# A change to a kernel

A Trainium2 kernel in raw Bass. Each change is traced through the code before it is run; then its result is given, and at the end why.

## The inputs

From the reference program:

~~~python
kernel_name = 'mk_conv_preact_d2_conv_nchw128_r2_3a5c0e'
~~~

The reference program's inputs, by name, type and shape:

~~~text
x: float32 [8, 64, 80, 80]
L0_conv_w_off: float32 [18, 64, 3, 3]
L0_conv_b_off: float32 [18]
L0_conv_w_conv: float32 [64, 64, 3, 3]
L0_conv_b_conv: float32 [64]
L1_conv_gamma: float32 [64]
L1_conv_beta: float32 [64]
L1_conv_w1: float32 [128, 64]
L1_conv_b1: float32 [128]
L1_conv_w2: float32 [64, 128]
L1_conv_b2: float32 [64]
~~~

## The kernel

This version passes the check below. Parts that the changes do not touch are left out, as marked.

~~~python
import itertools
from contextlib import ExitStack
import numpy as np
import concourse.bass as bass
from concourse import mybir
F32 = mybir.dt.float32
BF16 = mybir.dt.bfloat16
F16 = mybir.dt.float16
I32 = mybir.dt.int32
ALU = mybir.AluOpType
ACT = mybir.ActivationFunctionType
AX = mybir.AxisListType
N_IMG, C, H, W = 8, 64, 80, 80
PAIRS = N_IMG // 2
PX = H * W
P = 2 * C
TAPS = 9
GEN = 9
HID = 2 * C
WP = W + 2
HP = H + 2
BAND = 8
BANDS = H // BAND
LAST = PAIRS * BANDS
BPX = BAND * W
TILES = BPX // 128
NT = BANDS * TILES
ROWS = 4
CPX = ROWS * W
CHUNKS = H // ROWS
EPS = 1e-5
ENTRY = 2 * C
IMG_ENTRIES = W + PX
X0 = W + 1
SEG = 16
SPR = W // SEG
SLOTS = P // SEG
NSEG = H * SPR
AHEAD = 64
MAGIC = 12582912.0
STAT = 400
PIECES = 4
PIECE = PX // PIECES
PART = 4
LN_SHIFT = 2.0 ** 30
XBUFS = PAIRS
RING = 3
HALF_NT = NT // 2
ZRING = 3
_COLS = {}
# ... lines 51 to 56 left out
N_CONST = _n
def constants():
# ... lines 59 to 63 left out
    put("group", 0.5 * (k[:, None] // 2 == k[None, :] // 2))
    sel = np.zeros((P, 3, 4))
    for j in range(4):
        for dy in range(3):
            for part in (0, C):
                sel[part + PART * (3 * j + dy):part + PART * (3 * j + dy) + 3, dy, j] = 1.0
    sel = sel.reshape(P, 12)
    put("selz", sel)
    line = np.linspace(-1.0, 1.0, H, dtype=np.float32)
    pixel = np.arange(NT)[None, :] * P + k[:, None]
    put("grid", np.stack([line[pixel // W], line[pixel % W]], -1).reshape(P, NT * 2))
    blk = np.zeros((P, 32))
    blk[k, k // C] = 1.0
    put("blk", blk)
    code = np.random.RandomState(7).randint(1, 1 << 16, C)
    for name, part in (("hash_hi", code // 256 * 256), ("hash_lo", code % 256)):
        m = np.zeros((P, 32))
        m[k, k // C] = np.tile(part, 2)
        put(name, m)
    h = np.arange(H)
    put("tri", (h[:, None] < h[None, :]) * 1.0)
    put("pair", (h[:, None] == h[None, :]) * 1.0 + (h[:, None] + 1 == h[None, :]))
    put("iota", np.tile(np.arange(NSEG), (P, 1)))
    first = h[:, None] * W + np.arange(SPR) * SEG
    put("place", np.stack([first, 0 * first, first, first % W], 2).reshape(H, -1))
    q = np.arange(PAIRS)
    put("entry", np.stack([q * PX, q, 0 * q, 0 * q]))
    put("one", np.ones((P, 1)))
    put("order", h[:, None] * SPR + np.arange(SPR))
    j = np.arange(GEN)
    put("lower", np.tile((j[None, :] < j[:, None]).reshape(1, -1) * 1.0, (P, 1)))
    return c
class Chain:
    def __init__(self, eng, sem):
        self.eng, self.sem, self.n = eng, sem, 0
    def link(self, ins):
        ins.then_inc(self.sem, 1)
        self.n += 1
        self.eng.wait_ge(self.sem, self.n)
A_LEAD, D_LAG = 12, 14
NORM_IN_SLOT = {-2: 1, BANDS - 3: 2, 2 * BANDS - 3: 3}
STATS_SLOT = {-8: (1, 0, 3), -7: (1, 3, 6), -6: (1, 6, 10), -5: (1, 10, 12), -4: (1, 12, 14), -3: (1, 14, 16), 3: (2, 0, 4), 4: (2, 4, 8), 5: (2, 8, 12), 6: (2, 12, 16), 13: (3, 0, 4), 14: (3, 4, 8), 15: (3, 8, 12), 16: (3, 12, 16)}
LOAD_SLOT = {2: 1, 3: BANDS}
FIRST_SLOT, END_SLOT = -14, 66
NORM_STEPS = ((12, 13), (22, 23), (32, 33), (41, 42))
MAPS_STEPS = ((24, 25, 26, 27, 28, 29), (34, 35, 36, 37, 38, 39), (44, 45, 46, 47, 48, 49), (55, 57, 58, 60, 63, 64))
SPECIAL_STEPS = ((30, 31, 31, 32, 33, 33, 34), (41, 42, 42, 44, 45, 45, 46), (50, 51, 52, 54, 55, 56, 63))
TAIL = 26
FFN_SLOT = {40: 26, 43: 27, 44: 28, 46: 29, 48: 30, 49: 31, 52: 32, 55: 33, 56: 34, 57: 35, 59: 36, 62: 37, 63: 38, 64: 39}
LIST = 2560
ACT_STORES = 4
SHIFTS = [3 + 3 * (b % ZRING == 0 and b > 0) + 3 * (b % ZRING == ZRING - 1) + (b == 0) + (b == BANDS - 1) for b in range(BANDS)]
WHOLE = 2 * BANDS
ZFULL = 3000
SPREAD_SLOT = -4
LATE_STEPS = (-13, -12, -11, -10, -9)
TWO_BUFFERS = BANDS + 2
Z_OWN = 14
def shifts_before(i, u):
    return sum(SHIFTS[k % BANDS] if k >= WHOLE else 3 for k in range(Z_OWN, i) if k % 2 == u)
def table_bands(s):
    i = s + A_LEAD
    if s in (-2, -1):
        return (BANDS, BANDS + 1) if s == -1 else ()
    return (i,) if 0 <= i < LAST else ()
def offset_bands(s):
    i = s + A_LEAD - 2
    if s < 3:
        return {-2: (7, 8), -1: (9,), 0: (), 1: (10,), 2: (11, 12)}.get(s, (i - 1,) if i > 0 else ())
    return (i,) if i < LAST else ()
def pair_at(steps, s, step=0):
    return next((q for q, slots in enumerate(steps) if slots[step] == s), None)
def sums_bands(s):
    return (s - D_LAG,) if D_LAG <= s < D_LAG + LAST else ()
def difference_bands(s):
    i = s + 1 - D_LAG
    if s < LAST - 1:
        return (i,) if i >= 0 else ()
    return tuple(k for k in ((i, i + 1) if s == LAST - 1 else (i + 1,)) if k < LAST)
def ffn_bands(s):
    if s < LAST:
        return sums_bands(s)
    return (FFN_SLOT[s],) if s in FFN_SLOT else ()
def inside_all(i):
    return i if 0 <= i < LAST else None
def program(nc, x_d, x_rows_d, w_off_d, b_off_d, w_conv_d, b_conv_d, gamma_d, beta_d, w1_d, b1_d, w2_d, b2_d, const_d, tables, sums, kmap_d, list_i_d, list_f_d, out_d):
    with ExitStack() as ctx:
        def sb(name, shape, dt=F32):
            return ctx.enter_context(nc.sbuf_tensor(name, shape, dt))
        def sem(name):
            return ctx.enter_context(nc.semaphore(name))
        cst = sb("cst", [P, N_CONST])
        def const(name, rows=P):
            a, b = _COLS[name]
            return cst[0:rows, a:b]
        off_lhs = sb("off_lhs", [P, P])
        selz_h = sb("selz_h", [P, 12], F16)
        b_off_raw = sb("b_off_raw", [P, 2 * TAPS])
        conv_lhs = sb("conv_lhs", [P, 2, TAPS, C], F16)
        conv_scale = sb("conv_scale", [P, 4])
        ident_h = sb("ident_h", [P, P], F16)
        w1_dup = sb("w1_dup", [P, HID])
        w1_gain = sb("w1_gain", [P, 2, HID])
        w2_lhs = sb("w2_lhs", [HID, C])
        vec = sb("vec", [P, 8])
        b_conv, gamma, beta, b1, b2, b_both = (vec[:, k:k + 1] for k in range(6))
        grid_b = const("grid").rearrange("p (t o) -> p t o", o=2)
        hash_lhs = sb("hash_lhs", [P, 2, 32], BF16)
        blk_bf = sb("blk_bf", [P, 32], BF16)
        x_all = sb("x_all", [P, X0 + PAIRS * PX + 2 * W])
        xb = [x_all[:, q * PX:(q + 1) * PX + X0 + 2 * W] for q in range(PAIRS)]
        g_band = sb("g_band", [P, BPX])
        d_band = sb("d_band", [P, 2, BPX])
        m_band = sb("m_band", [96, BPX])
        e_band = sb("e_band", [P, 2, BPX])
        hid = sb("hid", [P, 2, 2, CPX])
        tok = sb("tok", [P, 2, TILES, 2, C])
        zband = sb("zband", [P, 2, BAND, WP], F16)
        zmoved = sb("zmoved", [P, (ZRING * BAND + 2) * W], F16)
        zeros_h = sb("zeros_h", [P, W], F16)
        zero_rows = sb("zero_rows", [W, C])
        gat = sb("gat", [P, 2, TILES, 2, 2 * ENTRY])
# ... lines 186 to 209 left out
        svs = sb("svs", [P, 2, 28])
        svr = sb("svr", [P, PAIRS, 4])
        cur = sb("cur", [P, 4])
        sa = sb("sa", [P, 24])
# ... lines 214 to 300 left out
        ps = ctx.enter_context(nc.psum_tensor("ps", [P, 8, 512], F32))
        flat = ps[:, :, :].rearrange("p b n -> p (b n)")
        TURN, CONV, TWO, FFN, SMALL = 0, 2, 4, 6, 7
# ... lines 304 to 345 left out
        def _(sp):
# ... lines 347 to 385 left out
            def shift_taps(i):
# ... lines 387 to 409 left out
                if b == BANDS - 1:
                    sp.dma_start(zmoved[0:P - 16, (at + BAND) * W:(at + BAND + 1) * W], zeros_h[0:P - 16, :]).then_inc(z_shift[u], 16)
            def store_sums(i):
                q, b = divmod(i, BANDS)
                sp.wait_ge(m_sb, AHEAD + 2 * i + 2)
                if b == 0 and q:
                    sp.wait_ge(maps_in, 16 * 4 * q)
                for k in (2, 1, 0):
                    sp.dma_start(sums[k][:, b * BPX:(b + 1) * BPX], sums_of(i)[32 * k:32 * k + 2, :]).then_inc(m_out[i % 2], 16)
# ... lines 419 to 450 left out
            def store_special(q):
                sp.wait_ge(r_done, AHEAD + q + 1)
                for u in range(2):
                    sp.wait_ge(y_out[u], AHEAD + 16 * pair_rows(q, u))
                for slot in range(SLOTS):
                    at = sp.value_load(lst[0:1, slot:slot + 1], min_val=0, max_val=PAIRS * PX - SEG)
                    sp.dma_start(out_d[:, bass.ds(at, SEG)], y_sp[:, slot * SEG:(slot + 1) * SEG]).then_inc(y_fix, 16)
# ... lines 458 to 483 left out
            def map_steps(s):
                q = pair_at(MAPS_STEPS, s)
                if q is not None:
                    load_maps(q)
                q = pair_at(MAPS_STEPS, s, 3)
                if q is not None:
                    store_counts(q)
                q = pair_at(MAPS_STEPS, s, 5)
                if q is not None:
                    load_counts(q)
                    store_list(q)
            for s in range(FIRST_SLOT, LAST):
                a = table_bands(s)
                if s == BANDS - A_LEAD:
                    zero_rows_out()
                if s == 1:
                    for k in range(BANDS):
                        sp.wait_ge(z_first_in[k], 16 * 3)
                if s == BANDS:
                    sp.wait_ge(ready, 3)
                    sp.wait_ge(off_ps, AHEAD + WHOLE)
                for q, first in LOAD_SLOT.items():
                    if first <= s < first + PIECES:
                        if q == 2 and s == first + 2:
                            for k in range(BANDS, Z_OWN):
                                sp.wait_ge(z_first_in[k], 16 * 3)
                        load_x_piece(q, s - first)
                map_steps(s)
                if a and a[0] >= WHOLE and a[0] % BANDS == 1:
                    shift_taps(a[0] - 1)
                for i in a:
                    if i >= BANDS:
                        store_tokens(i)
                for m in sums_bands(s):
                    store_sums(m)
                    store_y(m)
                for i in a:
                    if i < WHOLE or i % BANDS > 0:
                        shift_taps(i)
                if pair_at(SPECIAL_STEPS, s, 6) is not None:
                    store_special(pair_at(SPECIAL_STEPS, s, 6))
            for s in range(LAST, END_SLOT):
                if s > LAST:
                    for i in sums_bands(s - 1):
                        store_sums(i)
                map_steps(s)
                if s > LAST:
                    for i in ffn_bands(s - 1):
                        store_y(i)
                if pair_at(SPECIAL_STEPS, s, 6) is not None:
                    store_special(pair_at(SPECIAL_STEPS, s, 6))
            all_lists()
        @block.gpsimd
        def _(pool):
            for counter in (d_ok, z_ps, t_ps, wtok_ok, z_sb, z_high, tok_ok, w_sb, w_ps, x1_ok, m_ps, m_sb, feat_ok, h_sb, f_ps, y_ok, e_ok,
                            r_done, conv_ps, off_ps, *tok_out, *m_out, *z_shift, *y_out, *y_tail):
                pool.sem_inc(counter, AHEAD)
            nc.gpsimd.memset(zero_rows[:, :], 0.0).then_inc(pool_zero, 1)
            nc.gpsimd.memset(zeros_h[:, :], 0.0).then_inc(pool_zero, 1)
            nc.gpsimd.memset(zband[:], 0.0).then_inc(pool_zero, 1)
            nc.gpsimd.memset(z_first[:, :, :, 0:WP:WP - 1].rearrange("p b h w -> p (b h) w"), 0.0).then_inc(pool_zero, 1)
            nc.gpsimd.memset(zfull, 0.0).then_inc(pool_zero, 1)
            nc.gpsimd.memset(zmoved[:, :], 0.0).then_inc(pool_zero, 1)
            nc.gpsimd.memset(wring[:], 0.0).then_inc(pool_zero, 1)
            nc.gpsimd.memset(patch[:], 0.0).then_inc(pool_zero, 1)
            nc.gpsimd.memset(x_all[:, 0:X0], 0.0).then_inc(pool_zero, 1)
            nc.gpsimd.memset(x_all[:, X0 + PAIRS * PX:], 0.0).then_inc(pool_zero, 1)
            for k in range(PIECES):
                pool.dma_start(xb[1][:, X0 + k * PIECE:X0 + (k + 1) * PIECE], x_d[1][:, k * PIECE:(k + 1) * PIECE]).then_inc(x_in[1][k], 16)
            own = Chain(pool, pool_own)
            def downsample(i):
                q, b = divmod(i, BANDS)
                pool.wait_ge(x1_ok, AHEAD + i + 1)
                pool.wait_ge(d_ok, AHEAD + i - BANDS + 2)
                img = band_of(xb[q], b).rearrange("p (n b) -> p n b", b=2)
                own.link(nc.gpsimd.tensor_tensor(hsum[:, :], img[:, :, 0], img[:, :, 1], ALU.add))
                hs = hsum[:, :].rearrange("p (h a w) -> p h a w", a=2, w=W // 2)
                rows = xd[:, b * (BAND // 2) + 1:(b + 1) * (BAND // 2) + 1, :]
                own.link(nc.gpsimd.tensor_tensor(rows[:, :, 1:41], hs[:, :, 0, :], hs[:, :, 1, :], ALU.add))
                ins = nc.gpsimd.tensor_copy(rows[:, :, 0:42:41], rows[:, :, 1:41:39])
                if b == 0:
                    own.link(ins)
                    ins = nc.gpsimd.tensor_copy(xd[:, 0, :], xd[:, 1, :])
                if b == BANDS - 1:
                    own.link(ins)
                    ins = nc.gpsimd.tensor_copy(xd[:, 41, :], xd[:, 40, :])
                ins.then_inc(xd_ok, 1)
            def downsamples(s):
                for i in difference_bands(s):
                    if i % BANDS == 0:
                        downsample(i)
                    if i % BANDS < BANDS - 1:
                        downsample(i + 1)
            for n in range(LAST):
# ... lines 578 to 590 left out
                downsamples(n)
            for s in range(LAST, END_SLOT):
                downsamples(s)
        @block.scalar
        def _(act):
# ... lines 596 to 643 left out
            def high_part(n):
                u = n % 2
                act.wait_ge(corners_ok, n + 1)
                act.wait_ge(w_ps, AHEAD + n)
                nc.scalar.activation(wsplit[:, :, :, 0, :].rearrange("p t i c -> p (t i) c"),
                                     gat[:, u].rearrange("p t i (k c) -> p (t i) k c", k=2)[:, :, 0, 0:C],
                                     ACT.Copy).then_inc(high_ok, 1)
            def to_ring(n):
# ... lines 652 to 661 left out
                nc.scalar.activation(wring[:, :, at:at + BAND, 1:1 + W], image, ACT.Copy).then_inc(w_sb, 1)
            def features(i):
                q, b = divmod(i, BANDS)
                u, sv = i % 2, svs[:, q % 2]
                src = band_of(xb[q], b)
                act.wait_ge(norm_b, q + 1)
                act.wait_ge(x1_ok, AHEAD + i + 1)
                act.wait_ge(m_ps, AHEAD + 2 * (i - 1 if i > TAIL else i))
                s_out, q_out = features_of(i)
                nc.scalar.activation(s_out, src, ACT.Sign, bias=sv[:, 8:9], scale=sv[:, 7:8])
                nc.scalar.activation(q_out, src, ACT.Square, bias=sv[:, 8:9], scale=sv[:, 7:8])
                act.wait_ge(d_ok, AHEAD + i + 1)
                nc.scalar.activation(difference_of(i), difference_of(i), ACT.Abs, scale=sv[:, 7:8]).then_inc(feat_ok, 1)
            def pixel_sums(i, k):
                act.wait_ge(m_ps, AHEAD + 2 * i + k + 1)
                if k == 0 and i > 0:
                    act.wait_ge(m_out[(i - 1) % 2], AHEAD + 16 * 3 * ((i - 1) // 2 + 1))
                nc.scalar.activation(m_band[:, k * CPX:(k + 1) * CPX], ps[0:96, SMALL, 0:CPX], ACT.Copy).then_inc(m_sb, 1)
            def tail_sums(i):
                bank = CONV
                act.wait_ge(m_ps, AHEAD + 2 * i + 2)
                if i == TAIL + 1:
                    for u in range(2):
                        act.wait_ge(tok_out[u], AHEAD + 16 * 4 * ((LAST - BANDS) // 2))
                else:
                    act.wait_ge(m_out[i % 2], AHEAD + 16 * 3 * (i // 2))
                nc.scalar.activation(sums_of(i).rearrange("p (k n) -> p k n", k=2), ps[0:96, bank:bank + 2, 0:CPX], ACT.Copy).then_inc(m_sb, 2)
            def relu(i, k):
                q = i // BANDS
                act.wait_ge(bias_ok, q + 1)
                act.wait_ge(h_ps, 2 * i + k + 1)
                act.wait_ge(f_ps, AHEAD + 2 * i + k - 1)
                for im in range(2):
                    ins = nc.scalar.activation(hid[:, k, im, :], ps[:, hidden_bank(i, k) + im, 0:CPX], ACT.Relu, bias=b1_gain[:, q % 2, im:im + 1])
                ins.then_inc(h_sb, 1)
# ... lines 697 to 722 left out
            def norm_seeds(batch):
                act.wait_ge(r_dve, batch * 6 + 3)
                nc.scalar.activation(rn[:, 1], rn[:, 0], ACT.Ln, scale=LN_SHIFT).then_inc(ln_r, 1)
                act.wait_ge(ln_r, batch + 1)
                nc.scalar.activation(rn[:, 2], rn[:, 1], ACT.Exp, scale=-0.5).then_inc(r_act, 1)
# ... lines 728 to 730 left out
            def relu_special(batch):
                act.wait_ge(r_pe, batch * 4 + 3)
                for im in range(2):
                    ins = nc.scalar.activation(hid_sp[:, im, :], ps[:, TURN + im, 0:P], ACT.Relu, bias=b1)
                ins.then_inc(r_act, 1)
            def first_patches(q):
# ... lines 737 to 739 left out
                at = [act.value_load(lst[0:1, slot:slot + 1], min_val=0, max_val=PAIRS * PX - SEG) for slot in range(SLOTS)]
                patches(q, at, svr[:, q, 0:1], svr[:, q, 1:2])
                copies(at)
            def all_special():
                act.wait_ge(lst_ok, PAIRS)
                rounds = act.value_load(runs[0:1, 0:1], min_val=1, max_val=NSEG // SLOTS * PAIRS)
                with act.Fori(0, rounds) as i:
                    batch = i + (PAIRS - 1)
                    squares(batch)
                    act.wait_ge(list_in, 16)
                    at = [act.value_load(lists[0:1, 0, bass.ds(i * SLOTS + slot, 1)], min_val=0, max_val=PAIRS * PX - SEG)
                          for slot in range(ACT_STORES)]
                    q = act.value_load(lists[0:1, 1, bass.ds((i + 1) * SLOTS, 1)], min_val=0, max_val=PAIRS - 1)
                    after = [act.value_load(lists[0:1, 0, bass.ds((i + 1) * SLOTS + slot, 1)], min_val=0, max_val=PAIRS * PX - SEG)
                             for slot in range(SLOTS)]
                    norm_seeds(batch)
                    exponents(batch)
                    relu_special(batch)
                    act.wait_ge(r_dve, batch * 6 + 6)
                    act.wait_ge(lst_ok, PAIRS)
                    nc.scalar.activation(cur[:, 0:3], svr[:, bass.ds(q, 1), 0:3].rearrange("p a b -> p (a b)"), ACT.Copy).then_inc(cur_ok, 1)
                    act.wait_ge(cur_ok, i + 2)
                    act.wait_ge(lst_ok, PAIRS)
                    patches(batch + 1, after, cur[:, 0:1], cur[:, 1:2])
                    for k in range(LAST - 4, LAST):
                        stored, count = y_stored(k)
                        act.wait_ge(stored, AHEAD + 16 * (count + 1))
                    act.wait_ge(r_done, i + (AHEAD + PAIRS))
                    act.wait_ge(lst_ok, PAIRS)
                    for slot in range(ACT_STORES):
                        act.dma_start(out_d[:, bass.ds(at[slot], SEG)], y_sp[:, slot * SEG:(slot + 1) * SEG]).then_inc(y_fix, 16)
                    copies(after)
            def seed(q, k):
                sv = svs[:, q % 2]
                a, b = ((4, 6), (11, 12))[k]
                rsqrt_seed(sv[:, a:a + 1], sv[:, 5:6], sv[:, b:b + 1], ln_in, ln_out, 2 * q + k + 1)
            def special_squares(s):
                q = pair_at(SPECIAL_STEPS, s)
                if q is not None:
                    act.wait_ge(list_out, 16 * 2 * (q + 2))
                    squares(q)
            rsqrt_seed(sa[:, 4:5], sa[:, 5:6], sa[:, 6:7], ln_in_a, ln_out_a, 1)
            for s in range(FIRST_SLOT, LAST):
                n, a, a1 = inside_all(s), table_bands(s), table_bands(s + 1)
                norm, norm_in = pair_at(NORM_STEPS, s), NORM_IN_SLOT.get(s)
                for m in sums_bands(s):
                    relu(m, 0)
                    pixel_sums(m, 0)
                special_squares(s)
                if pair_at(SPECIAL_STEPS, s, 1) is not None:
                    norm_seeds(pair_at(SPECIAL_STEPS, s, 1))
                if n is not None:
                    high_part(n)
                for m in sums_bands(s):
                    relu(m, 1)
                if pair_at(SPECIAL_STEPS, s, 4) is not None:
                    relu_special(pair_at(SPECIAL_STEPS, s, 4))
                for i in a1:
                    if i < BANDS:
                        normalised(i)
                for i in a:
                    if i >= BANDS:
                        tokens(i)
                    elif i > 0:
                        shift_tap(i - 1)
                if s == SPREAD_SLOT:
                    spread_scales()
                if s == BANDS - A_LEAD:
                    shift_tap(BANDS - 1)
                    shifts_times_sums(0)
                for m in sums_bands(s):
                    pixel_sums(m, 1)
                if norm is not None:
                    seed(norm, 0)
                for i in a:
                    partial_sums(i)
                if norm_in is not None:
                    rsqrt_seed(sa[:, 4:5], sa[:, 5:6], sa[:, 6:7], ln_in_a, ln_out_a, norm_in + 1)
                if n is not None:
                    to_ring(n)
                if pair_at(SPECIAL_STEPS, s, 2) is not None:
                    exponents(pair_at(SPECIAL_STEPS, s, 2))
                if norm is not None:
                    seed(norm, 1)
                for i in sums_bands(s + 1):
                    features(i)
                for i in ffn_bands(s + 1):
                    own_term(i)
                for i in a1:
                    if i >= BANDS:
                        normalised(i)
                if -1 < s < BANDS - 1:
                    shifts_times_sums(s + 1)
                if pair_at(MAPS_STEPS, s, 5) is not None:
                    first_patches(pair_at(MAPS_STEPS, s, 5))
            for s in range(LAST, END_SLOT):
                f, norm = ffn_bands(s), pair_at(NORM_STEPS, s)
                if s == LAST:
                    for k in range(2):
                        relu(TAIL, k)
                        pixel_sums(TAIL, k)
                else:
                    for i in sums_bands(s - 1):
                        if i > TAIL:
                            tail_sums(i)
                    if norm is not None:
                        seed(norm, 0)
                        seed(norm, 1)
                for i in sums_bands(s + 1):
                    features(i)
                for i in ffn_bands(s + 1):
                    own_term(i)
                if s > LAST:
                    for m in f:
                        relu(m, 0)
                        relu(m, 1)
                if pair_at(SPECIAL_STEPS, s, 4) is not None:
                    relu_special(pair_at(SPECIAL_STEPS, s, 4))
                special_squares(s)
                if pair_at(SPECIAL_STEPS, s, 1) is not None:
                    norm_seeds(pair_at(SPECIAL_STEPS, s, 1))
                if pair_at(SPECIAL_STEPS, s, 2) is not None:
                    exponents(pair_at(SPECIAL_STEPS, s, 2))
                q = pair_at(MAPS_STEPS, s, 5)
                if q is not None:
                    if q == PAIRS - 1:
                        nc.scalar.activation(cur[:, 0:3], svr[:, q, 0:3], ACT.Copy).then_inc(cur_ok, 1)
                    first_patches(q)
            all_special()
        @block.vector
        def _(v):
            own = Chain(v, dve)
            link = own.link
            for t in (off_lhs,):
                nc.vector.memset(t[:], 0.0).then_inc(setup_dve, 1)
            nc.vector.memset(cum[:], 1.0).then_inc(setup_dve, 1)
            nc.vector.memset(done_mark[:], 0.0).then_inc(setup_dve, 1)
            nc.vector.memset(below[:], -1.0e9).then_inc(setup_dve, 1)
            v.wait_ge(setup_dve, 4)
            def next_stats(q, first, end):
                for n in range(first, end):
                    v.wait_ge(x_in[q][(n * STAT) // PIECE], 16)
                    ins = nc.vector.bn_stats(stats_a[:, n * 6:(n + 1) * 6], xb[q][:, X0 + n * STAT:X0 + (n + 1) * STAT])
                if end == 16:
                    link(ins)
            def variance(t, bank, taken, given, count):
                v.wait_ge(taken, count)
                link(nc.vector.tensor_copy(t[:, 2:4], ps[:, bank, 0:2]))
                link(nc.vector.tensor_tensor(t[:, 9:10], t[:, 0:1], t[:, 2:3], ALU.subtract))
                link(nc.vector.tensor_tensor(t[:, 9:10], t[:, 9:10], t[:, 9:10], ALU.mult))
                link(nc.vector.tensor_tensor(t[:, 10:11], t[:, 9:10], t[:, 3:4], ALU.add))
                nc.vector.tensor_scalar(t[:, 4:5], t[:, 10:11], EPS, None, ALU.add).then_inc(given, 1)
            def refine(t, val, seed, dst, taken, count):
                v.wait_ge(taken, count)
                link(nc.vector.tensor_tensor(t[:, 9:10], seed, seed, ALU.mult))
                link(nc.vector.tensor_tensor(t[:, 9:10], t[:, 9:10], val, ALU.mult))
                link(nc.vector.tensor_scalar(t[:, 9:10], t[:, 9:10], -0.5, 1.5, ALU.mult, ALU.add))
                link(nc.vector.tensor_tensor(dst, t[:, 9:10], seed, ALU.mult))
            def input_norm_begin(q):
                link(nc.vector.bn_aggr(sa[:, 0:2], stats_a[:, :]))
# ... lines 900 to 1006 left out
            def add_columns(n):
                g2 = gat[:, n % 2].rearrange("p t i (k c) -> p (t i) k c", k=2)
                return nc.vector.tensor_tensor(g2[:, :, 0, :], g2[:, :, 0, :], g2[:, :, 1, :], ALU.add)
# ... lines 1010 to 1026 left out
            def residual(n):
                q, b = n // BANDS, n % BANDS
                v.wait_ge(conv_ps, AHEAD + 2 * n + 2)
                for k in range(PIECES):
                    v.wait_ge(x_in[q][k], 16)
                xs = band_of(xb[q % XBUFS], b).rearrange("p (k n) -> p k n", k=2)
                nc.vector.scalar_tensor_tensor(out=xs, in0=ps[:, CONV:CONV + 2, 0:CPX], scalar=conv_scale[:, 2:3], in1=xs,
                                               op0=ALU.mult, op1=ALU.add).then_inc(x1_ok, 1)
# ... lines 1035 to 1055 left out
            def norm_gain(q):
# ... lines 1057 to 1063 left out
                nc.vector.tensor_scalar(w1_gain[:, q % 2, :], w1_dup[:, :], sv[:, 15:16], None, ALU.mult).then_inc(gain_ok, 1)
                link(nc.vector.tensor_copy(svr[:, q, 0:2], sv[:, 7:9]))
                link(nc.vector.tensor_copy(svr[:, q, 2:3], sv[:, 14:15]))
                link(nc.vector.tensor_scalar(sv[:, 23:24], sv[:, 15:16], 1.0, None, ALU.add))
                nc.vector.tensor_tensor(sv[:, 24:25], sv[:, 16:17], b_both, ALU.add).then_inc(norm_b, 1)
# ... lines 1069 to 1168 left out
            def listed(q):
# ... lines 1170 to 1184 left out
                v.wait_ge(lst_ok, q + 1)
            def products(batch, gain, link):
                v.wait_ge(r_act, batch * 5 + 1)
                v.wait_ge(lst_ok, 1)
                for n, dy in enumerate((0, 2)):
                    edge = patch[:, :, dy, :]
                    ins = nc.vector.tensor_tensor(edge, edge, inside[:, n].unsqueeze(2).broadcast_to([P, SLOTS, SEG + 2]), ALU.mult)
                link(ins)
                for n, dx in ((2, 0), (3, SEG + 1)):
                    edge = patch[:, :, :, dx]
                    ins = nc.vector.tensor_tensor(edge, edge, inside[:, n].unsqueeze(2).broadcast_to([P, SLOTS, 3]), ALU.mult)
                ins.then_inc(r_dve, 1)
                v.wait_ge(r_dve, batch * 6 + 1)
                v.wait_ge(lst_ok, 1)
                center = patch[:, :, 1, 1:1 + SEG]
                for dy in range(3):
                    ins = nc.vector.tensor_tensor(split_pixels(prod[:, 3 * dy:3 * dy + 3, :]), windows(dy),
                                                  center.unsqueeze(1).broadcast_to([P, 3, SLOTS, SEG]), ALU.mult)
                ins.then_inc(r_dve, 1)
                link(nc.vector.tensor_scalar(agg1[:].rearrange("p (s w) -> p s w", s=SLOTS), center, gain, beta, ALU.mult, ALU.add))
# ... lines 1205 to 1253 left out
                nc.vector.tensor_tensor(agg0[:], agg0[:], agg1[:, :], ALU.add).then_inc(r_dve, 1)
                v.wait_ge(r_dve, batch * 6 + 6)
                link(nc.vector.tensor_tensor(x_sp[:], x_sp[:], agg0[:], ALU.add))
            def special_output(batch):
                v.wait_ge(r_pe, batch * 4 + 4)
                v.wait_ge(lst_ok, 1)
                nc.vector.tensor_tensor(y_sp[:, :], ps[:, SMALL, 0:P], x_sp[:], ALU.add).then_inc(r_done, 1)
            def all_special():
                v.wait_ge(y_fix, 16 * SLOTS * (PAIRS - 1))
                rounds = v.value_load(runs[0:1, 0:1], min_val=1, max_val=NSEG // SLOTS * PAIRS)
                with v.Fori(0, rounds) as i:
                    batch = i + (PAIRS - 1)
                    LINKS = 32
                    k_own = [0]
                    def rlink(ins):
                        k_own[0] += 1
                        ins.then_inc(r_own, 1)
                        v.wait_ge(r_own, i * LINKS + k_own[0])
                    products(batch, cur[:, 2:3], rlink)
                    norms(batch, rlink)
                    similarities(batch, rlink)
                    ranks(batch, rlink)
                    weights(batch, rlink)
                    aggregate(batch, rlink)
                    special_output(batch)
                    v.wait_ge(place_in, (i + 1) * 16)
                    masks(place_b[:, 0], place_b[:, 1], rlink)
                    assert k_own[0] == LINKS, k_own
                    v.wait_ge(y_fix, (batch + 1) * (16 * SLOTS))
                nc.vector.memset(done_mark[:, 0:1], 0.0).then_inc(pair_done, 1)
            next_stats(0, 0, 16)
            input_norm_begin(0)
            variance(sa, SMALL, grp_out_a, ln_in_a, 1)
            input_norm_end(0)
            setup_offsets()
            setup_rest()
            def both_differences(i):
                v.wait_ge(xd_ok, i + (1 if i % BANDS == BANDS - 1 else 2))
                difference(i)
            def at_begin(s):
                for step, work in ((2, counts), (4, ranked), (5, listed)):
                    if pair_at(MAPS_STEPS, s, step) is not None:
                        work(pair_at(MAPS_STEPS, s, step))
                q = pair_at(SPECIAL_STEPS, s)
                if q is not None:
                    products(q, svr[:, q, 2:3], link)
                for step, work in ((1, norms), (3, weights), (4, aggregate)):
                    if pair_at(SPECIAL_STEPS, s, step) is not None:
                        work(pair_at(SPECIAL_STEPS, s, step), link)
                if pair_at(SPECIAL_STEPS, s, 6) is not None:
                    special_output(pair_at(SPECIAL_STEPS, s, 6))
            def in_middle(s):
                for step, work in ((1, spread), (3, chosen)):
                    if pair_at(MAPS_STEPS, s, step) is not None:
                        work(pair_at(MAPS_STEPS, s, step))
            def at_end(s):
                for step, work in ((0, extremes), (2, marks)):
                    if pair_at(MAPS_STEPS, s, step) is not None:
                        work(pair_at(MAPS_STEPS, s, step))
            for s in range(FIRST_SLOT, LAST):
                n, a, r = inside_all(s), table_bands(s), inside_all(s - 2)
                norm, norm_in = pair_at(NORM_STEPS, s), NORM_IN_SLOT.get(s)
                if s < 0:
                    for i in {-2: (6, 7), -1: (8, 9)}.get(s, offset_bands(s - 1)):
                        positions(i)
                        if i % 5 == 4:
                            indices(0, i // 5)
                at_begin(s)
                if n is not None:
                    link(weighted(n, 0))
                    link(weighted(n, 1))
                if s == 0:
                    low_sums(BANDS)
                if s > 0:
                    for i in offset_bands(s - 1):
                        positions(i)
                if n is not None:
                    link(add_columns(n))
                    add_rows(n)
                if r is not None:
                    residual(r)
                if pair_at(SPECIAL_STEPS, s, 2) is not None:
                    similarities(pair_at(SPECIAL_STEPS, s, 2), link)
                if norm is not None:
                    variance(svs[:, norm % 2], SMALL, grp_out, ln_in, norm + 1)
                if norm_in is not None:
                    variance(sa, SMALL, grp_out_a, ln_in_a, norm_in + 1)
                if pair_at(NORM_STEPS, s, 1) is not None:
                    norm_bias(pair_at(NORM_STEPS, s, 1))
                in_middle(s)
                if n is not None:
                    low_part(n)
                if s == 0:
                    low_sums(BANDS + 1)
                for m in ffn_bands(s):
                    output(m, 0)
                for i in difference_bands(s):
                    both_differences(i)
                if norm is not None:
                    norm_scale(norm)
                if norm_in is not None:
                    input_norm_end(norm_in)
                for i in a:
                    if i < BANDS or s >= 0:
                        low_sums(i)
                for m in ffn_bands(s):
                    output(m, 1)
                if r is not None:
                    measure(r)
                    if r % BANDS == BANDS - 1:
                        norm_begin(r // BANDS)
                if pair_at(SPECIAL_STEPS, s, 2) is not None:
                    ranks(pair_at(SPECIAL_STEPS, s, 2), link)
                if norm is not None:
                    norm_gain(norm)
                at_end(s)
                for i in offset_bands(s - 1):
                    if i % 5 == 4 and i >= BANDS:
                        indices(i // BANDS, i % BANDS // 5)
                if s in LATE_STEPS:
                    late_setup(LATE_STEPS.index(s))
                if s in STATS_SLOT:
                    next_stats(*STATS_SLOT[s])
                if s + 1 in NORM_IN_SLOT:
                    input_norm_begin(NORM_IN_SLOT[s + 1])
            for s in range(LAST, END_SLOT):
                f, norm = ffn_bands(s - 1) if s > LAST else (), pair_at(NORM_STEPS, s)
                if s == LAST:
                    residual(LAST - 2)
                    measure(LAST - 2)
                if norm is not None:
                    variance(svs[:, norm % 2], SMALL, grp_out, ln_in, norm + 1)
                early = any(pair_at(*at) is not None for at in ((SPECIAL_STEPS, s, 4), (SPECIAL_STEPS, s, 6), (MAPS_STEPS, s, 2)))
                if early:
                    at_begin(s)
# ... lines 1389 to 1406 left out
                if pair_at(SPECIAL_STEPS, s, 2) is not None:
                    similarities(pair_at(SPECIAL_STEPS, s, 2), link)
                    ranks(pair_at(SPECIAL_STEPS, s, 2), link)
                at_end(s)
            all_special()
        @block.tensor
        def _(pe):
# ... lines 1414 to 1477 left out
            def turn_back(n):
                pe.wait_ge(wtok_ok, AHEAD + n + 1)
                take(TURN)
                for im in range(2):
                    for t in range(TILES):
                        k = im * TILES + t
                        ins = nc.tensor.transpose(flat[:, TURN * 512 + k * C:TURN * 512 + (k + 1) * C].bitcast(F16),
                                                  wsplit[:, t, im].rearrange("p a c -> p (a c)"), ident_h[:, :])
                ins.then_inc(w_ps, 1)
                read[TURN] = (w_sb, AHEAD + n + 1)
            def convolve(n, k):
                b = n % BANDS
                first = 1 + BAND * (n % RING) + k * ROWS
                if k == 1 and b < BANDS - 1:
                    pe.wait_ge(w_sb, AHEAD + n + 2)
                else:
                    pe.wait_ge(w_sb, AHEAD + n + 1)
                if k == 0:
                    pe.wait_ge(x1_ok, AHEAD + n)
                order = (4, 0, 1, 2, 3, 5, 6, 7, 8)
                for a in range(2):
                    for t in order:
                        dy, dx = t // 3, t % 3
                        lo = 1 if b == 0 and k == 0 and dy == 0 else 0
                        hi = ROWS - 1 if b == BANDS - 1 and k == 1 and dy == 2 else ROWS
                        for im in range(2):
                            ins = nc.tensor.matmul(ps[im * C:(im + 1) * C, CONV + k, lo * W:hi * W], conv_lhs[:, a, t, :],
                                                   wring[:, im, first - 1 + dy + lo:first - 1 + dy + hi, dx:dx + W],
                                                   start=(a == 0 and t == order[0]), stop=(a == 1 and t == order[-1]))
                ins.then_inc(conv_ps, 1)
            def hidden(i, k):
                q, b = divmod(i, BANDS)
                TWO = hidden_bank(i, k)
                pe.wait_ge(gain_ok, q + 1)
                pe.wait_ge(x1_ok, AHEAD + i + 1)
                take(TWO)
                for im in range(2):
                    a = slice(im * C, (im + 1) * C)
                    ins = nc.tensor.matmul(ps[:, TWO + im, 0:CPX], w1_gain[a, q % 2, :], chunk_of(xb[q], b, k)[a, :], start=True, stop=True)
                ins.then_inc(h_ps, 1)
                read[TWO] = (h_sb, AHEAD + 2 * i + k + 1)
            def second(i, k):
                bank = output_bank(i, k)
                pe.wait_ge(h_sb, AHEAD + 2 * i + k + 1)
                take(bank)
                for im in range(2):
                    ins = nc.tensor.matmul(ps[im * C:(im + 1) * C, bank, 0:CPX], w2_lhs[:, :], hid[:, k, im, :], start=True, stop=True)
                ins.then_inc(f_ps, 1)
                read[bank] = (y_ok, AHEAD + 2 * i + k + 1)
            def pixel_sums(i, k):
                u = i % 2
                pe.wait_ge(feat_ok, AHEAD + i + 1)
                take(SMALL)
                part = slice(k * CPX, (k + 1) * CPX)
                nc.tensor.matmul(ps[0:32, SMALL, 0:CPX], const("blk"), difference_of(i)[:, part], start=True, stop=True)
                for j in range(2):
                    nc.tensor.matmul(ps[32:64, SMALL, 0:CPX], hash_lhs[:, j, :], s_band[:, part], start=(j == 0), stop=(j == 1))
                nc.tensor.matmul(ps[64:96, SMALL, 0:CPX], blk_bf[:, :], q_band[:, part], start=True, stop=True).then_inc(m_ps, 1)
                read[SMALL] = (m_sb, AHEAD + 2 * i + k + 1)
            def tail_sums(i):
                bank = CONV
                s_in, q_in = features_of(i)
                pe.wait_ge(feat_ok, AHEAD + i + 1)
                take(bank)
                for k in range(2):
                    part = slice(k * CPX, (k + 1) * CPX)
                    nc.tensor.matmul(ps[0:32, bank + k, 0:CPX], const("blk"), difference_of(i)[:, part], start=True, stop=True)
                    for j in range(2):
                        nc.tensor.matmul(ps[32:64, bank + k, 0:CPX], hash_lhs[:, j, :], s_in[:, part], start=(j == 0), stop=(j == 1))
                    nc.tensor.matmul(ps[64:96, bank + k, 0:CPX], blk_bf[:, :], q_in[:, part], start=True, stop=True).then_inc(m_ps, 1)
                read[bank] = (m_sb, AHEAD + 2 * i + 2)
            def small_step(q, step):
                SMALL = map_bank(q)
# ... lines 1551 to 1624 left out
            def after_first(s):
# ... lines 1626 to 1630 left out
                for step in (1, 3):
                    if pair_at(MAPS_STEPS, s, step) is not None:
                        small_step(pair_at(MAPS_STEPS, s, step), step)
                if s < LAST:
                    special_hidden(s)
            def special_hidden(s):
                q = pair_at(SPECIAL_STEPS, s, 4)
                if q is not None:
                    take(TURN)
                    hidden_special(q)
                    read[TURN] = (r_act, q * 5 + 5)
            def at_end(s):
                for at, step in ((1, 2), (3, 4), (4, 5)):
                    if pair_at(MAPS_STEPS, s, at) is not None:
                        small_step(pair_at(MAPS_STEPS, s, at), step)
                q = pair_at(SPECIAL_STEPS, s)
                if q is not None:
                    take(SMALL)
                    patch_dots(q)
                    read[SMALL] = (r_dve, q * 6 + 3)
                q = pair_at(SPECIAL_STEPS, s, 3)
                if q is not None:
                    take(TURN)
                    take(SMALL)
                    spread_weights(q)
                    read[TURN] = read[SMALL] = (r_dve, q * 6 + 6)
                if s >= LAST:
                    special_hidden(s)
                q = pair_at(SPECIAL_STEPS, s, 5)
                if q is not None:
                    take(SMALL)
                    second_special(q)
                    read[SMALL] = (r_done, AHEAD + q + 1)
            def spread_scales():
                pe.wait_ge(spread_ok, 1)
                take(SMALL)
                nc.tensor.matmul(ps[:, SMALL, 0:2 * P], const("one").broadcast_to([P, P]), spread_in, start=True, stop=True).then_inc(spread_ok, 1)
                read[SMALL] = (spread_ok, 3)
            group_mean(sa, grp_in_a, grp_out_a, 1, ln_in_a, 1)
            pe.wait_ge(off_ok, 1)
            for s in range(FIRST_SLOT, LAST):
                n, c1, c0 = inside_all(s), inside_all(s - 2), inside_all(s - 1)
                a = table_bands(s)
                for m in sums_bands(s):
                    hidden(m, 0)
                    pixel_sums(m, 0)
                if c1 is not None:
                    convolve(c1, 1)
                output_mean(s)
                after_first(s)
                for m in sums_bands(s):
                    hidden(m, 1)
                    second(m, 0)
                if s == -1:
                    offsets(BANDS - 1)
                for i in a:
                    if i >= BANDS:
                        tokens(i)
                for m in sums_bands(s):
                    pixel_sums(m, 1)
                for i in a:
                    partial_sums(i)
                if s == LATE_STEPS[3]:
                    late_setup()
                if s == SPREAD_SLOT:
                    spread_scales()
                if n is not None:
                    turn_back(n)
                for m in sums_bands(s):
                    second(m, 1)
                if c0 is not None:
                    convolve(c0, 0)
                if s != -1:
                    for i in offset_bands(s):
                        offsets(i)
                at_end(s)
            for s in range(LAST, END_SLOT):
                if s == LAST:
                    convolve(LAST - 2, 1)
                    hidden(TAIL, 0)
                    pixel_sums(TAIL, 0)
                    convolve(LAST - 1, 0)
                    convolve(LAST - 1, 1)
                    read[CONV] = (x1_ok, AHEAD + LAST)
                    hidden(TAIL, 1)
                    pixel_sums(TAIL, 1)
                else:
                    output_mean(s)
                    for m in ffn_bands(s - 1):
                        second(m, 0)
                        second(m, 1)
                    after_first(s)
                    for i in sums_bands(s):
                        tail_sums(i)
                    for m in ffn_bands(s):
                        hidden(m, 0)
                        hidden(m, 1)
                at_end(s)
            all_special()
_INS = ["x", "L0_conv_w_off", "L0_conv_b_off", "L0_conv_w_conv", "L0_conv_b_conv", "L1_conv_gamma", "L1_conv_beta",
        "L1_conv_w1", "L1_conv_b1", "L1_conv_w2", "L1_conv_b2"]
def first_rows(x):
    rows = np.zeros((2, IMG_ENTRIES, 2, C), np.float32)
    for im in range(2):
        pixels = x[im].reshape(C, PX).transpose(1, 0)
        rows[im, W:, 0, :] = pixels
        rows[im, :PX, 1, :] = pixels
    return rows.reshape(2 * IMG_ENTRIES, ENTRY)
def kernel(**inputs):
    import concourse.bacc as bacc
    from concourse.bass_utils import run_bass_kernel_spmd as run
    nc = bacc.Bacc("TRN2", target_bir_lowering=False, num_devices=1)
    arrays, args = {}, []
    for name in _INS:
        a = np.ascontiguousarray(inputs[name])
        if name == "x":
            a = a.reshape(PAIRS, P, PX)
        arrays[name] = a
        args.append(nc.dram_tensor(name, a.shape, F32, kind="ExternalInput").ap())
        if name == "x":
            arrays["x_rows"] = first_rows(np.asarray(inputs[name]))
            args.append(nc.dram_tensor("x_rows", arrays["x_rows"].shape, F32, kind="ExternalInput").ap())
    arrays["consts"] = constants()
    args.append(nc.dram_tensor("consts", (P, N_CONST), F32, kind="ExternalInput").ap())
    args.append({q: nc.dram_tensor(f"table{q}", (2 * IMG_ENTRIES, ENTRY), F32).ap() for q in range(1, PAIRS)})
    args.append(nc.dram_tensor("sums", (3, 2, PX), F32).ap())
    args.append(nc.dram_tensor("kmap_d", (PAIRS * PX, 2), F32).ap())
    args.append(nc.dram_tensor("list_i_d", (1, 2, LIST), I32).ap())
    args.append(nc.dram_tensor("list_f_d", (1, 2, LIST), F32).ap())
    out = nc.dram_tensor("y", (P, PAIRS * PX), F32, kind="ExternalOutput").ap()
    program(nc, *args, out)
    r = run(nc, [arrays], core_ids=[0])
    return r.results[0]["y"].reshape(2, C, PAIRS, H, W).transpose(2, 0, 1, 3, 4).reshape(N_IMG, C, H, W)
~~~

## The check

Each version is built for the chip and then run in the instruction-level simulator with its race detector on. The run must end, and the outputs must be finite and agree with the reference within bounds. A version can fail by a data race, a semaphore race, a deadlock, NaN or inf, wrong values, a read of memory that it has not written, or a refusal by the build. The simulator fills memory that was never written with NaN and refuses most reads of bytes that still belong to an earlier tile.

## Change 1, to the kernel above

~~~diff
--- before.py
+++ after.py
@@ -104,12 +104,13 @@
 NORM_IN_SLOT = {-2: 1, BANDS - 3: 2, 2 * BANDS - 3: 3}
 STATS_SLOT = {-8: (1, 0, 3), -7: (1, 3, 6), -6: (1, 6, 10), -5: (1, 10, 12), -4: (1, 12, 14), -3: (1, 14, 16), 3: (2, 0, 4), 4: (2, 4, 8), 5: (2, 8, 12), 6: (2, 12, 16), 13: (3, 0, 4), 14: (3, 4, 8), 15: (3, 8, 12), 16: (3, 12, 16)}
 LOAD_SLOT = {2: 1, 3: BANDS}
-FIRST_SLOT, END_SLOT = -14, 66
+FIRST_SLOT, END_SLOT = -14, 60
 NORM_STEPS = ((12, 13), (22, 23), (32, 33), (41, 42))
-MAPS_STEPS = ((24, 25, 26, 27, 28, 29), (34, 35, 36, 37, 38, 39), (44, 45, 46, 47, 48, 49), (55, 57, 58, 60, 63, 64))
-SPECIAL_STEPS = ((30, 31, 31, 32, 33, 33, 34), (41, 42, 42, 44, 45, 45, 46), (50, 51, 52, 54, 55, 56, 63))
+MAPS_STEPS = ((24, 25, 26, 27, 28, 29), (34, 35, 36, 37, 38, 39), (44, 45, 46, 47, 48, 49), (50, 51, 52, 53, 54, 58))
+SPECIAL_STEPS = ((30, 31, 31, 32, 33, 33, 34), (41, 42, 42, 44, 45, 45, 46), (50, 51, 52, 53, 54, 55, 57))
 TAIL = 26
-FFN_SLOT = {40: 26, 43: 27, 44: 28, 46: 29, 48: 30, 49: 31, 52: 32, 55: 33, 56: 34, 57: 35, 59: 36, 62: 37, 63: 38, 64: 39}
+FFN_SLOT = {40: 26, 43: 27, 44: 28, 46: 29, 48: 30, 49: 31, 50: 32, 51: 33, 52: 34, 53: 35, 54: 36, 55: 37, 56: 38, 58: 39}
+SUMS_SLOT = {41: (27,), 42: (28,), 43: (29,), 44: (30, 31), 45: (32, 33), 46: (34, 35), 47: (36, 37), 48: (38, 39)}
 LIST = 2560
 ACT_STORES = 4
 SHIFTS = [3 + 3 * (b % ZRING == 0 and b > 0) + 3 * (b % ZRING == ZRING - 1) + (b == 0) + (b == BANDS - 1) for b in range(BANDS)]
@@ -134,12 +135,14 @@
 def pair_at(steps, s, step=0):
     return next((q for q, slots in enumerate(steps) if slots[step] == s), None)
 def sums_bands(s):
-    return (s - D_LAG,) if D_LAG <= s < D_LAG + LAST else ()
+    if s > LAST:
+        return SUMS_SLOT.get(s, ())
+    return (s - D_LAG,) if s >= D_LAG else ()
 def difference_bands(s):
     i = s + 1 - D_LAG
     if s < LAST - 1:
         return (i,) if i >= 0 else ()
-    return tuple(k for k in ((i, i + 1) if s == LAST - 1 else (i + 1,)) if k < LAST)
+    return (i, i + 1) if s == LAST - 1 else sums_bands(s + 2)
 def ffn_bands(s):
     if s < LAST:
         return sums_bands(s)
@@ -524,7 +527,7 @@
                     store_special(pair_at(SPECIAL_STEPS, s, 6))
             for s in range(LAST, END_SLOT):
                 if s > LAST:
-                    for i in sums_bands(s - 1):
+                    for i in sums_bands(s - 1)[-1:] + sums_bands(s)[:-1]:
                         store_sums(i)
                 map_steps(s)
                 if s > LAST:
@@ -785,11 +788,11 @@
                 for m in sums_bands(s):
                     relu(m, 0)
                     pixel_sums(m, 0)
-                special_squares(s)
                 if pair_at(SPECIAL_STEPS, s, 1) is not None:
                     norm_seeds(pair_at(SPECIAL_STEPS, s, 1))
                 if n is not None:
                     high_part(n)
+                special_squares(s)
                 for m in sums_bands(s):
                     relu(m, 1)
                 if pair_at(SPECIAL_STEPS, s, 4) is not None:
@@ -839,13 +842,13 @@
                         relu(TAIL, k)
                         pixel_sums(TAIL, k)
                 else:
-                    for i in sums_bands(s - 1):
+                    for i in sums_bands(s - 1)[-1:] + sums_bands(s)[:-1]:
                         if i > TAIL:
                             tail_sums(i)
                     if norm is not None:
                         seed(norm, 0)
                         seed(norm, 1)
-                for i in sums_bands(s + 1):
+                for i in sums_bands(s + 1)[:1]:
                     features(i)
                 for i in ffn_bands(s + 1):
                     own_term(i)
@@ -853,6 +856,8 @@
                     for m in f:
                         relu(m, 0)
                         relu(m, 1)
+                for i in sums_bands(s + 1)[1:]:
+                    features(i)
                 if pair_at(SPECIAL_STEPS, s, 4) is not None:
                     relu_special(pair_at(SPECIAL_STEPS, s, 4))
                 special_squares(s)
@@ -1294,14 +1299,17 @@
                 for step, work in ((2, counts), (4, ranked), (5, listed)):
                     if pair_at(MAPS_STEPS, s, step) is not None:
                         work(pair_at(MAPS_STEPS, s, step))
-                q = pair_at(SPECIAL_STEPS, s)
-                if q is not None:
-                    products(q, svr[:, q, 2:3], link)
+                if s >= LAST:
+                    first_products(s)
                 for step, work in ((1, norms), (3, weights), (4, aggregate)):
                     if pair_at(SPECIAL_STEPS, s, step) is not None:
                         work(pair_at(SPECIAL_STEPS, s, step), link)
                 if pair_at(SPECIAL_STEPS, s, 6) is not None:
                     special_output(pair_at(SPECIAL_STEPS, s, 6))
+            def first_products(s):
+                q = pair_at(SPECIAL_STEPS, s)
+                if q is not None:
+                    products(q, svr[:, q, 2:3], link)
             def in_middle(s):
                 for step, work in ((1, spread), (3, chosen)):
                     if pair_at(MAPS_STEPS, s, step) is not None:
@@ -1330,6 +1338,7 @@
                 if n is not None:
                     link(add_columns(n))
                     add_rows(n)
+                first_products(s)
                 if r is not None:
                     residual(r)
                 if pair_at(SPECIAL_STEPS, s, 2) is not None:
@@ -1698,12 +1707,12 @@
                     turn_back(n)
                 for m in sums_bands(s):
                     second(m, 1)
+                at_end(s)
                 if c0 is not None:
                     convolve(c0, 0)
                 if s != -1:
                     for i in offset_bands(s):
                         offsets(i)
-                at_end(s)
             for s in range(LAST, END_SLOT):
                 if s == LAST:
                     convolve(LAST - 2, 1)
@@ -1720,11 +1729,13 @@
                         second(m, 0)
                         second(m, 1)
                     after_first(s)
-                    for i in sums_bands(s):
+                    for i in sums_bands(s)[:1]:
                         tail_sums(i)
                     for m in ffn_bands(s):
                         hidden(m, 0)
                         hidden(m, 1)
+                    for i in sums_bands(s)[1:]:
+                        tail_sums(i)
                 at_end(s)
             all_special()
 _INS = ["x", "L0_conv_w_off", "L0_conv_b_off", "L0_conv_w_conv", "L0_conv_b_conv", "L1_conv_gamma", "L1_conv_beta",
~~~

### Trace

1. The hunks in order.
- Constants: `END_SLOT` 66 to 60; pair 3's maps move to slots 50–54 and 58, pair 2's special steps to 50–55 and 57; `FFN_SLOT` is packed; `SUMS_SLOT` is new.
- `sums_bands`, `difference_bands`: two bands per slot from slot 44 and slot 42 in turn; touches `xd_ok`, `d_ok`, `feat_ok`, `m_ps`, `m_sb`.
- SP tail: new order of `store_sums` (`m_out`, `sums`).
- ACT main loop: `special_squares` moves behind `high_part`.
- ACT tail: `tail_sums` reordered, `features` split around `relu`.
- DVE: `products` moves behind `add_rows` for `s < LAST`.
- PE main loop: `at_end` moves before `convolve(c0, 0)` and `offsets` (banks SMALL, TURN).
- PE tail: `tail_sums` split around `hidden` (bank CONV).
No new tensor, operand or instruction form appears.

2. Coverage, with `LAST` = 40. `sums_bands(40)` = (26,), slots 41–48 give 27 to 39, later slots give (). `difference_bands(39)`: i = 26, so (26, 27). Then slot 40 gives `sums_bands(42)` = (28,), 41 gives 29, 42 gives (30, 31), up to 46 giving (38, 39). SP and ACT lists: 41: 26; 42: 27; 43: 28; 44: 29, 30; 45: 31, 32; 46: 33, 34; 47: 35, 36; 48: 37, 38; 49: 39. Each band appears once, ascending, so the counts of `m_ps`, `m_sb`, `d_ok`, `feat_ok`, `xd_ok` stay in band order. The last `FFN_SLOT` key is 58, and `store_y(39)` falls in slot 59, inside `range(40, 60)`.

3. Can ACT's `features` block on ACT's own later work? It waits `m_ps >= AHEAD + 2 * (i - 1)` for i > 26, so PE `tail_sums(i-2)` must be done. That needs `take(bank)`, presumably the stored `read[bank]`, which is ACT `tail_sums(i-3)`. ACT order:
- 43: t28, f30, relu 27, f31.
- 44: t29, t30, f32, relu 28, f33.
- 45: t31, t32, f34, f35.
- 47: t35, t36, f38, f39.
f31 needs t28, f33 needs t30, f35 needs t32, f39 needs t36. Each stands earlier in the ACT stream. PE slot 44 runs T30, `hidden(28)`, T31: T30 needs t29 and f30, T31 needs t30 and f31, all ahead. The same wait protects the feature buffers if `features_of` alternates by parity; its body is left out.

4. ACT `tail_sums(i)` waits `m_out[i % 2] >= AHEAD + 48 * (i // 2)`. For i = 31 that is 15 stores on the odd counter, bands 1 to 29; for i = 39, 19 stores, up to band 37. SP stores in band order, and `store_sums(i)` waits `m_sb >= AHEAD + 2 * i + 2`. The reuse of `sums_of(i)` is thus held by the store of band i-2 whatever the slot.

5. `store_sums(30)` now comes in SP slot 44 and overwrites `sums` columns of band 0. It waits `maps_in >= 16 * 4 * 3`, which needs `load_maps(2)`. `MAPS_STEPS[2][0]` = 44, and in the tail loop `store_sums` precedes `map_steps(s)`. SP order for slot 44 is therefore `store_sums(29)`, `store_sums(30)`, then `load_maps(2)`. Before the change slot 45 stored band 30, after `load_maps(2)` in slot 44.

6. Can that wait be met without `load_maps(2)`? The wait reads `if b == 0 and q: sp.wait_ge(maps_in, 16 * 4 * q)`. For i = 30, `divmod(30, 10)` gives q = 3, b = 0, so the target is 192. Check against the passing schedule:
- `store_sums(10)` in slot 24 waits for 64, and in the main loop `map_steps(24)` with `load_maps(0)` precedes it.
- `store_sums(20)` in slot 34 waits for 128, after `load_maps(1)`.
The constant `16 * 4 * q` therefore counts four DMAs per pair, pairs 0 to q-1. `load_maps` is left out, so its increments are not seen. The only printed caller is `map_steps` on SP, at slots 24, 34, 44 and 50.

7. Recount of slot 44. `sums_bands(43)[-1:]` = (29,) and `sums_bands(44)[:-1]` = (30, 31)[:-1] = (30,). The printed tail loop reads `for i in ...: store_sums(i)`, then `map_steps(s)`. When SP reaches the wait in `store_sums(30)`, it has issued `load_maps(0)` and `load_maps(1)` only, worth 128 by the count of step 6. The loads that raise `maps_in` to 192 lie behind the wait in the same instruction stream.

8. Could another source fill the gap? The purpose of the wait is that `sums` holds one pair only (shape `(3, 2, PX)`, written at `b * BPX`), so pair 2's sums have to be loaded before band 30 overwrites them. Such a load cannot precede `store_sums(29)`, the last band of pair 2, which is also in slot 44. No printed line on another engine increments `maps_in`. The Trainium skill, "DMA: Bandwidth & Descriptors", says a semaphore wait happens on the issuing sequencer before dispatch. SP therefore stops at this wait and never issues `load_maps(2)`.

9. What follows. Band 30 is never stored, so ACT `tail_sums(32)` waits for `m_out[0] >= AHEAD + 48 * 16`, bands 0 to 30, for ever. PE T33 then waits in `take(CONV)`, and DVE's map steps for pair 2 lack their input. Every engine ends in a wait.

10. Earlier places that could fail first, in the main loop. `SPECIAL_STEPS[0]` starts at slot 30.
- ACT `high_part(30)` waits `corners_ok >= 31` and `w_ps >= AHEAD + 30`, then `squares(0)` follows.
- DVE `products(0)` now comes after `add_rows(30)` and waits `r_act >= 1`. Since `add_rows` precedes `products` on DVE and `high_part` precedes `squares` on ACT, the new order has no cycle, if `add_rows` (left out) gives `corners_ok`.
- `patch` and `inside` accesses keep their waits on `r_act` and `lst_ok`, which move with the body.

11. PE `at_end(s)` before `convolve(c0, 0)`. Each use of SMALL and TURN goes through `take` and sets `read[...]`; `convolve` uses CONV. Does DVE work awaited by `at_end(30)` depend on `convolve(29, 0)`? `residual(28)` waits `conv_ps >= AHEAD + 58`, given by `convolve(28, 1)` early in PE slot 30, so it does not. In slot 33 `take(TURN)` waits for `w_sb >= AHEAD + 34`, ACT `to_ring(33)`, whose waits are left out. With `RING` = 3, band 33 takes the ring place of band 30, last read by `convolve(31, 0)` in slot 32; an edge row may involve more, which the printed lines do not settle. `offsets` and `small_step` are left out as well.

12. Slots 50–59 pack maps, special steps and FFN bands more tightly, but they lie behind the stall of slot 44 and are not reached.

13. Weighing. The stall at `sp.wait_ge(maps_in, 16 * 4 * q)` in `store_sums(30)` is fixed by SP program order and arises on every schedule. It rests on `load_maps` being the source of `maps_in`, which the counts 64 and 128 support. The main-loop reorderings show no race on the printed lines, and an unseen cycle there would also be a hang. The forecast is a deadlock.

Verdict before the run: it deadlocks (chance of passing: 4 in 100).

### Result

The version deadlocked.

~~~text
DeadlockException: Deadlock detected!
simulate(): machine quiescent with 16 timeline(s) still parked — deadlock:
  Core 0: SP waits for an instruction of its own.
  The program has branches, so an instruction said to be still to come may never run.
  Core 0: SP is stuck at I-1034 (DMACopy, kernel.py:421): maps_in (Sem188) is 128 and must be >= 192. SP I-1040 (DMACopy, kernel.py:435) would add 16, but comes 4 instructions after this wait, on the same engine; 7 more instructions would add to it.
  Core 0: ACT is stuck at I-5503 (EventSemaphore, just before kernel.py:691): m_ps (Sem184) is 128 and must be >= 130. PE I-15656 (Matmult, kernel.py:1556) would add 1, but comes 8 instructions after I-15646, where PE is stuck; 15 more instructions would add to it.
  Core 0: PL is stuck at I-16137 (EventSemaphore, just after kernel.py:572): barrier_Pool_Activation_PE_DVE_SP_gather (Sem96) is 0 and must be >= 4. ACT I-16128 (Drain) would add 1, but comes 384 instructions after I-5503, where ACT is stuck; 3 more instruction
~~~

## Trying a fix

Step 7 found it: SP holds `maps_in` at 128 and needs 192 in `store_sums(30)`, while `load_maps(2)` follows on SP. The repair must store band 29, run `map_steps(44)`, then store band 30. Splitting the SP list supplies that order and keeps `SUMS_SLOT`.

~~~diff
--- before.py
+++ after.py
@@ -528,8 +528,10 @@
             for s in range(LAST, END_SLOT):
                 if s > LAST:
-                    for i in sums_bands(s - 1)[-1:] + sums_bands(s)[:-1]:
+                    for i in sums_bands(s - 1)[-1:]:
                         store_sums(i)
                 map_steps(s)
                 if s > LAST:
+                    for i in sums_bands(s)[:-1]:
+                        store_sums(i)
                     for i in ffn_bands(s - 1):
                         store_y(i)
~~~

Slot 44 on SP becomes band 29, `load_maps(2)`, band 30, so the loads behind 192 are issued before the wait. Every band is still stored once and in order. In slot 47 band 36 now follows `store_counts(2)`, but ACT needs that store only for band 38 in slot 49. The main risk is a second fault in slots 50 to 59, whose packed steps the stall hid and whose bodies are partly left out. Chance of passing: 77 in 100.

The patched version passed the check.

The run confirms the split on SP and that slots 50 to 59 end with correct values; it was not run on a chip. The patch cures the stall. It also puts `store_sums(36)` behind `store_counts(2)`, more order than needed. The forecast's "band 38 in slot 49" is false: ACT runs `tail_sums(38)` in slot 48. The main loop already has `map_steps` before `store_sums`, so nothing else needs mending.

## Why change 1 failed

A wait cannot be met by a later instruction of its own stream; the code and the message bear this out. Before the change band 30 was stored one slot after `load_maps(2)`, which protected the wait. A chip would hang too (not run): the Trainium skill, "DMA: Bandwidth & Descriptors", puts a DMA's semaphore wait on the issuing sequencer before dispatch.

The trace in hindsight. Steps 5 to 7 decided it; the message confirms step 6's inference about the left-out `load_maps`.

Step 9 is false in "`tail_sums(32)` waits for `m_out[0]`" and "PE T33 then waits". ACT parks earlier, on `m_ps` >= 130 = 64 + 2·32 + 2. The value 128 covers bands 0 to 31, so PE stops before band 32's first increment, likely in `small_step` for pair 2.

Step 11 is false in "In slot 33 `take(TURN)` waits for `w_sb >= AHEAD + 34`". That take in `at_end` is in slot 32, on `AHEAD + 33`, `to_ring(32)`.

Steps 10 and 11 rested on left-out `add_rows` and `to_ring`; the patched version keeps those reorderings and passed. The failing run did not reach slots 50 to 59; the patched version ran them as the change set them.

To carry over. When a slot table moves work to another slot in a raw Bass kernel, write out that engine's stream for the slots concerned. For each wait whose place relative to the increments has changed, check that the increments it needs to reach its count, as far as the same engine issues them, stand before it.
